# A change to a kernel

A Trainium2 kernel in raw Bass. Each change is traced through the code before it is run; then its result is given, and at the end why.

## The inputs

From the reference program:

~~~python
kernel_name = 'mk_flamingo_gated_d1_seqx_r4_1186a5'
~~~

The reference program's inputs, by name, type and shape:

~~~text
x: float32 [32, 256, 256]
ctx_2048: float32 [32, 77, 512]
g_xattn: float32 [1]
g_ffn: float32 [1]
L0_xattn_Wq: float32 [256, 1024]
L0_xattn_Wkv: float32 [512, 2048]
L0_xattn_null_kv: float32 [2, 64]
L0_xattn_Wout: float32 [1024, 256]
L0_xattn_ln_scale: float32 [256]
L0_xattn_ln_bias: float32 [256]
L0_ffn_Wr: float32 [256, 32]
L0_ffn_br: float32 [32]
L0_ffn_Wg_s: float32 [256, 128]
L0_ffn_bg_s: float32 [128]
L0_ffn_Wu_s: float32 [256, 128]
L0_ffn_bu_s: float32 [128]
L0_ffn_Wd_s: float32 [128, 256]
L0_ffn_bd_s: float32 [256]
L0_ffn_Wg: float32 [32, 256, 128]
L0_ffn_bg: float32 [32, 128]
L0_ffn_Wu: float32 [32, 256, 128]
L0_ffn_bu: float32 [32, 128]
L0_ffn_Wd: float32 [32, 128, 256]
L0_ffn_bd: float32 [32, 256]
~~~

## The kernel

This version passes the check below. Parts that the changes do not touch are left out, as marked.

~~~python
from contextlib import ExitStack
import concourse.bass as bass
from concourse import mybir
F32 = mybir.dt.float32
F32R = mybir.dt.float32r
I32 = mybir.dt.int32
U32 = mybir.dt.uint32
ACT = mybir.ActivationFunctionType
ALU = mybir.AluOpType
AX = mybir.AxisListType
P = 128
B, N, D = 32, 256, 256
M, CTX = 77, 512
J = M + 1
HEADS, DH = 16, 64
INNER = HEADS * DH
PAIRS = HEADS // 2
HP = PAIRS // 2
TT = N // P
DC, CC = D // P, CTX // P
T = B * N
SCALE = DH ** -0.5
LN_EPS, OUT_EPS = 1e-5, 1e-6
ROUTED, TOPK = 32, 8
I = 128
EW = 2 * DC * I + D
PACKED = EW + 2
LOWEST = -3.0e38
PAGE = 512
PQ = PAGE // P
PAGES = T * TOPK // PAGE + ROUTED
OPENED = PAGES - 1
ROW = D + ROUTED
FILLS = PAGES // 4
DENSE = T // PAGE
ROUNDS = DENSE + OPENED
DEPTH = 4
XT = 3
ONES = slice(3 * ROUTED, 3 * ROUTED + 2)
CG, CBLOCKS = 8, 2
CGROUPS = B // CG
CROWS = CG * M
CBATCHES = CG // CBLOCKS
CCOLS = CROWS // CBLOCKS
CTILES = -(-CROWS // P)
CRING = ["K00", "K01", "C4"] + [f"K0{i}" for i in range(2, PAIRS)] + [f"K1{i}" for i in range(PAIRS)] + [
    "V00", "V01", "V10", "V11", "C0", "V20", "V21", "C1", "V30", "V31", "C2", "V40", "V41", "C3"]
CBANK = 8
PIECE, STAGES = 1024, 4
COLS = PIECE // CC
CTURN = -(-len(CRING) // CBANK) * CBANK
KPART = 2
KSLOTS = 3
VSLOTS = 2
RING = ["X", "N2", "Oa", "T0a", "Ob", "T1a", "L", "Q0", "T1b", "Q1", "PV0a", "PV0b", "R", "T2a", "T3a", "Q2", "T3b", "Q3",
        "PV1a", "PV1b"]
BANK = {"X": 1, "N2": 2, "Oa": 3, "T0a": 0, "Ob": 3, "T1a": 1, "L": 2, "Q0": 0, "T1b": 1, "Q1": 2, "PV0a": 1, "PV0b": 0, "R": 3,
        "T2a": 2, "T3a": 1, "Q2": 0, "T3b": 3, "Q3": 2, "PV1a": 1, "PV1b": 0}
NBANK = 4
EVICTED = [n for n in RING if n[0] not in "OLR"]
UNITS = 2 * TT
REST = J - DH
BUFFERS = 3
FLIGHT = 4
LAST_PICKS = 8
ROUTE_AFTER = {"T1a": ["logits", "top", "mask"], "PV0b": ["placed"], "T3a": ["affinity"], "T3b": ["opened", "page", "moved"],
               "Q3": ["slot"], "PV1a": ["key"], "PV1b": ["weight"]}
ROUTE = ["biased", "logits", "top", "without_top", "mask", "placed", "next_end", "divisor", "affinity", "picked", "total",
         "total_safe", "opened", "over", "page", "total_inv", "moved", "owner", "page_shift", "over_shift", "cursor", "grown",
         "slot", "scaled_inv", "key", "page_end", "top_key", "weight", "kept"]
def runs(name, b):
    if name in ("N2", "L", "R"):
        return 2 <= b <= B + 1
    if name[0] == "O":
        return 1 <= b <= B
    return 0 <= b < B if name[0] in "TP" else -1 <= b < B - 1
def fills_by(b):
    return 0 if b < 0 else min(FILLS, 3 * (b + 1), 9 + 2 * (b - 2), 13 + (b - 4))
def nth(names, name, b):
    return (b + 1) * len(names) + (names.index(name) + 1)
def split_product(eng, out, left, right, start=True, stop=True):
    eng.matmul(out, left[0], right[0], start=start, stop=False)
    eng.matmul(out, left[1], right[0], start=False, stop=False)
    return eng.matmul(out, left[0], right[1], start=False, stop=stop)
def routed(name, b):
    return (b - 2) * len(ROUTE) + ROUTE.index(name) + 1
def iterations(step):
    for b in range(-2, B + 2):
        step(b, b % 2, b // 2)
def counted(names, semaphore):
    left_out = [0]
    def skip():
        left_out[0] += 1
    def signal(instruction):
        instruction.then_inc(semaphore, 1 + left_out[0])
        left_out[0] = 0
    return skip, signal
def context_phase(nc, ctx, dram, wq, wo, first_x):
    def sb(name, shape, dt=F32):
        return ctx.enter_context(nc.sbuf_tensor(name, shape, dt))
    def sem(name):
        return ctx.enter_context(nc.semaphore(name))
    ident = sb("ident0", [P, P])
    wkv = [sb(f"wkv_{s}", [P, CC, 2 * INNER], F32R) for s in "hl"]
    stage = [sb(f"stage{i}", [P, PIECE]) for i in range(STAGES)]
    rows = sb("ctx_rows", [P, CTILES, CTX])
    ctxT = [sb(f"ctxT_{s}", [P, CC, CROWS], F32R) for s in "hl"]
    keys = [[sb(f"keys{i}_{s}", [P, CBATCHES, KPART, 2 * J], F32R) for s in "hl"] for i in range(KSLOTS)]
    null_k = sb("null_k", [P, 1])
    values = [sb(f"values{i}", [P, 2, INNER], F32R) for i in range(VSLOTS)]
    banks = [ctx.enter_context(nc.psum_tensor(f"bank{i}", [P, 512], F32)) for i in range(CBANK)]
    w_loaded = [sem(f"w_loaded{i}") for i in range(STAGES)]
    w_hi, w_lo, made = sem("w_hi"), sem("w_lo"), sem("made0")
    rows_loaded = [sem(f"ctx_rows_loaded{t}") for t in range(CTILES)]
    keys_stored = [sem(f"keys_stored{i}") for i in range(KSLOTS)]
    values_stored = [sem(f"values_stored{i}") for i in range(VSLOTS)]
    full, hi, lo = sem("full"), sem("hi"), sem("lo")
    null_loaded, keys_zeroed, null_hi = sem("null_loaded"), sem("keys_zeroed"), sem("null_hi")
    pieces = [(dram["Wkv"].rearrange("(c p) n -> p c n", p=P)[:, :, j:j + COLS], [w[:, :, j:j + COLS] for w in wkv], 1.0)
              for j in range(0, 2 * INNER, COLS)]
    pieces += [(dram["Wq"][c * P:(c + 1) * P, :], [w[:, c, :] for w in wq], SCALE) for c in range(DC)]
    of_piece = PIECE // D
    pieces += [(dram["Wout"].rearrange("(c p) n -> p c n", p=P)[:, q:q + of_piece, :], [w[:, q:q + of_piece, :] for w in wo], 1.0)
               for q in range(0, PAIRS, of_piece)]
    def staged(i):
        shape = pieces[i][1][0].shape
        s = stage[i % STAGES][:, :]
        return s.rearrange("p (c n) -> p c n", c=shape[1]) if len(shape) == 3 else s
    ctx_rows = dram["ctx"].rearrange("b m c -> (b m) c")
    keys_out = [dram[f"keys_{s}"].rearrange("b p f -> p b f") for s in "hl"]
    def size(t):
        return min(P, CROWS - t * P)
    def bank(name):
        return banks[CRING.index(name) % CBANK]
    def made_in(name, g):
        return g < CGROUPS - 1 if name in ("C0", "C1", "C2", "C3") else g >= 0
    def at(names, name, g):
        return (g + 1) * len(names) + names.index(name) + 1
    def key_unit(name, g):
        return PAIRS // KPART * (g * CBLOCKS + int(name[1])) + int(name[2]) // KPART
    halves = [(slice(0, DH), 0), (slice(DH, P), J)]
    def value_unit(name, g):
        return g * CTILES + int(name[1])
# ... lines 144 to 146 left out
            def load_rows(t, g):
                sp.dma_start(rows[0:size(t), t, :], ctx_rows[g * CROWS + t * P:g * CROWS + t * P + size(t), :]).then_inc(rows_loaded[t], 16)
            def load_piece(i):
                if i >= STAGES:
                    sp.wait_ge(w_lo, i - STAGES + 1)
                sp.dma_start(staged(i), pieces[i][0]).then_inc(w_loaded[i % STAGES], 16)
# ... lines 153 to 198 left out
        def _(pool):
            pool.memset(ident[:, :], 0.0).then_inc(made, 1)
            pool.wait_ge(made, 1)
            pool.affine_select(out=ident[:, :], in_=ident[:, :], compare_op=ALU.not_equal, fill=1.0, base=0,
                               pattern=[[-1, P]], channel_multiplier=1).then_inc(made, 1)
            for slot in keys:
                for tile in slot:
                    last = pool.memset(tile[:, :, :, :].rearrange("p b q j -> p (b q j)").bitcast(F32), 0.0)
            last.then_inc(keys_zeroed, 1)
# ... lines 208 to 210 left out
            def split_high(i):
                _, dst, factor = pieces[i]
                act.wait_ge(w_loaded[i % STAGES], 16 * (i // STAGES + 1))
                act.activation(dst[0], staged(i), ACT.Copy, scale=factor).then_inc(w_hi, 1)
# ... lines 215 to 259 left out
            def split_low(i):
                _, dst, factor = pieces[i]
                dve.wait_ge(w_hi, i + 1)
                dve.scalar_tensor_tensor(out=dst[1], in0=staged(i), scalar=factor, in1=dst[0].bitcast(F32),
                                         op0=ALU.mult, op1=ALU.subtract).then_inc(w_lo, 1)
# ... lines 265 to 305 left out
            def free(name, g):
                i, step = CRING.index(name) - CBANK, g
                while True:
                    if i < 0:
                        i, step = i + CTURN, step - 1
                    if step < -1:
                        return
                    if i < len(CRING) and made_in(CRING[i], step):
                        pe.wait_ge(lo, at(CRING, CRING[i], step))
                        return
                    i -= CBANK
            def step(g):
                for name in CRING:
                    if not made_in(name, g):
                        skip()
                        continue
                    free(name, g)
                    ps, i = bank(name), int(name[1])
                    if name[0] == "C":
                        ahead = 0 if name == "C4" else 1
                        pe.wait_ge(rows_loaded[i], 16 * (g + ahead + 1))
                        for c in range(CC):
                            last = pe.transpose(ps[:, c * P:c * P + size(i)], rows[0:size(i), i, c * P:(c + 1) * P],
                                                ident[0:size(i), 0:size(i)])
                    elif name[0] == "K":
                        if name[2] == "0":
                            pe.wait_ge(lo, at(CRING, "C4", g) if i else at(CRING, "C3", g - 1))
                        if g == 0 and i == 0:
                            pe.wait_ge(w_lo, int(name[2]) * P // COLS + 1)
                        col = int(name[2]) * P
                        for c in range(CC):
                            last = split_product(pe, ps[:, 0:CCOLS], [w[:, c, col:col + P] for w in wkv],
                                                 [t[:, c, i * CCOLS:(i + 1) * CCOLS] for t in ctxT], c == 0, c == CC - 1)
                    else:
                        if name == "V00" and g == 0:
                            pe.wait_ge(w_lo, 2 * CC)
                        col = INNER + int(name[2]) * 512
                        for c in range(CC):
                            last = split_product(pe, ps[0:size(i), :], [t[:, c, i * P:i * P + size(i)] for t in ctxT],
                                                 [w[:, c, col:col + 512] for w in wkv], c == 0, c == CC - 1)
                    signal(last)
            pe.wait_ge(made, 2)
            for g in range(-1, CGROUPS):
                step(g)
def weight_views(w):
    return (w[:, 0:DC * I].rearrange("p (c i) -> p c i", c=DC), w[:, DC * I:2 * DC * I].rearrange("p (c i) -> p c i", c=DC),
            w[:, 2 * DC * I:EW])
def attention_phase(nc, ctx, dram, wq, wo, opened_by, rows, kept_index, ahead):
    def sb(name, shape, dt=F32):
        return ctx.enter_context(nc.sbuf_tensor(name, shape, dt))
    def sem(name):
        return ctx.enter_context(nc.semaphore(name))
    ident = sb("ident", [P, P])
    scale_row = sb("scale_row", [P, D])
    bias_row = sb("bias_row", [P, D])
    gate = sb("gate", [P, 2])
    blank = sb("blank", [P, PQ, ROW])
    null_v = sb("null_v", [1, DH])
    null_rows = sb("null_rows", [1, 2, 2, DH], F32R)
    x_in = sb("x_in", [P, TT, D])
    x_res = sb("x_res", [P, TT, D])
    xn = sb("xn", [P, TT, D])
    xnT = [sb(f"xnT_{s}", [P, DC, N], F32R) for s in "hl"]
    kT = [sb(f"kT_{s}", [P, PAIRS, 2 * J], F32R) for s in "hl"]
    v_main = [sb(f"v_main{i}", [P, 2, PAIRS, P], F32R) for i in range(2)]
    v_rest = [sb(f"v_rest{i}", [P, 2, 2, HP, P], F32R) for i in range(2)]
    qT = [sb(f"qT_{s}", [P, PAIRS, N], F32R) for s in "hl"]
    outT = [sb(f"outT_{s}", [P, PAIRS, N], F32R) for s in "hl"]
    exps = [sb(f"exps{i}", [P, PAIRS, J]) for i in range(2)]
    probs = [sb(f"probs{i}", [P, PAIRS * J]) for i in range(2)]
    minus_max = [sb(f"minus_max{u}", [P, PAIRS]) for u in range(UNITS)]
    row_sum = [sb(f"row_sum{u}", [P, PAIRS]) for u in range(UNITS)]
    row_inv = [sb(f"row_inv{u}", [P, PAIRS]) for u in range(UNITS)]
    stats = [sb(f"stats{i}", [P, TT, 6]) for i in range(3)]
    mean_var = [sb(f"mean_var{i}", [P, TT, 2]) for i in range(3)]
    minus_half = sb("minus_half", [P, TT])
    eps_col = [sb(f"eps_col{i}", [P, TT]) for i in range(3)]
    minus_mean = [sb(f"minus_mean{i}", [P, TT]) for i in range(3)]
    var_eps = [sb(f"var_eps{i}", [P, TT]) for i in range(3)]
    rstd = [sb(f"rstd{i}", [P, TT]) for i in range(3)]
    shift = [sb(f"shift{i}", [P, TT]) for i in range(3)]
    z = sb("z", [P, TT, D])
    x1 = [sb(f"x1_{i}", [P, TT, D]) for i in range(2)]
    x2T = [sb(f"x2T_{s}", [P, DC, N], F32R) for s in "hl"]
    router = sb("router_raw", [P, DC, ROUTED])
    router_w = sb("router_split", [P, DC, 2, ROUTED], F32R)
    router_bias = sb("router_bias", [P, ROUTED])
    shared = sb("shared", [P, EW])
    bias_rows = sb("bias_rows", [3 * ROUTED, D])
    shared_row = sb("shared_row", [1, D])
    shared_row_split = [sb(f"shared_row_{s}", [1, D], F32R) for s in "hl"]
    before = sb("before", [P, P], F32R)
    every = sb("every", [P, P], F32R)
    triangle = sb("triangle", [P, P])
    gate2 = sb("gate2", [P, 2])
    logits = sb("logits", [P, TT, ROUTED])
    exp_logits = sb("exp_logits", [P, TT, ROUTED])
    divisor = sb("divisor", [P, TT, ROUTED])
    affinity = sb("affinity", [P, TT, ROUTED])
    picked = sb("picked", [P, TT, ROUTED])
    top = sb("top", [P, TT, TOPK])
    without_top = sb("without_top", [P, TT, ROUTED])
    mask = sb("mask", [P, TT, ROUTED], F32R)
    total = sb("total", [P, TT])
    total_safe = sb("total_safe", [P, TT])
    total_inv = sb("total_inv", [P, TT])
    scaled_inv = sb("scaled_inv", [P, TT])
    ones = sb("ones", [P, ROUTED])
    cursor = sb("cursor", [P, ROUTED])
    page_end = sb("page_end", [P, ROUTED])
    placed = sb("placed", [P, TT, ROUTED])
    next_end = sb("next_end", [P, ROUTED])
    opened = sb("opened", [P, ROUTED])
    page = [sb(f"page{i}", [P, ROUTED]) for i in range(2)]
    moved = sb("moved", [P, ROUTED])
    page_shift = sb("page_shift", [P, ROUTED])
    over = sb("over", [P, TT, ROUTED])
    over_shift = sb("over_shift", [P, TT, ROUTED])
    slot = sb("slot", [P, TT, ROUTED])
    key = sb("key", [P, TT, ROUTED])
    top_key = sb("top_key", [P, TT, TOPK])
    grown = sb("grown", [P, ROUTED])
    pT = [sb(f"pT_{s}", [P, HP + 1, N], F32R) for s in "hl"]
    sim = [ctx.enter_context(nc.psum_tensor(f"sim{i}", [P, 2, 512], F32)) for i in range(2)]
    ring = [ctx.enter_context(nc.psum_tensor(f"ring{i}", [P, 512], F32)) for i in range(NBANK)]
    const_loaded, zeroed, made = sem("const_loaded"), sem("zeroed"), sem("made")
    null_loaded, null_hi, null_lo, null_placed = sem("null_v_loaded"), sem("null_v_hi"), sem("null_v_lo"), sem("null_v_placed")
    gate_ready, rows_ready = sem("gate_ready"), sem("rows_ready")
    x_loaded, res_loaded = sem("x_loaded"), sem("res_loaded")
    keys_loaded = sem("keys_loaded")
    values_loaded = [sem(f"values_loaded{i}") for i in range(2)]
    x1_stored = [sem(f"x1_stored{i}") for i in range(2)]
    weights_stored, scattered = ([sem(f"{n}{i}") for i in range(BUFFERS)] for n in ("weights_stored", "scattered"))
    x2_stored = sem("x2_stored")
    route_made, routing_set, blank_made = sem("route_made"), sem("routing_set"), sem("blank_made")
    filled = [sem(f"filled{i}") for i in range(FLIGHT)]
    ahead_loaded, shared_gated, shared_hi, x2_ahead = sem("ahead_loaded"), sem("shared_gated"), sem("shared_hi"), sem("x2_ahead")
    shared_row_ready, stack_cleared, stack_placed = sem("shared_row_ready"), sem("stack_cleared"), sem("stack_placed")
    router_hi, router_lo, exp_logits_done = sem("router_hi"), sem("router_lo"), sem("exp_logits_done")
    ring_full, ring_hi, ring_lo = sem("ring_full"), sem("ring_hi"), sem("ring_lo")
    sim_full, max_done, exp_done = sem("sim_full"), sem("max_done"), sem("exp_done")
    inv_done, probs_ready = sem("inv_done"), sem("probs_ready")
    stats_done, aggregated, var_done, eps_done, rstd_done, shift_done, applied = (
        [sem(f"{n}{i}") for i in range(3)] for n in ("stats_done", "aggregated", "var_done", "eps_done", "rstd_done", "shift_done", "applied"))
    biased, scaled, summed = sem("biased"), sem("scaled"), sem("summed")
    x_tiles = dram["x"].rearrange("b (t p) d -> b p t d", p=P)
    x1_tiles = dram["x1"].rearrange("(b t p) d -> b p t d", t=TT, p=P)
    x2_cols = [dram[f"x2T_{s}"].rearrange("c p n -> p c n") for s in "hl"]
    weight_tiles = dram["weights"].rearrange("(b t p) e -> b p t e", t=TT, p=P)
    def main_values(batch, part, pair):
        return v_main[batch % 2][:, part, pair, :]
    def rest_values(batch, part, half, pair):
        return v_rest[batch % 2][0:PAIRS * REST, part, half, pair, :]
    def buffer(batch):
        return rows[batch % BUFFERS]
    def bank(name):
        return ring[BANK[name]]
    def scores(u):
        return sim[u % 2][:, :, 0:4 * J].rearrange("p a (h j) -> p a h j", j=J)
    def destination(name):
        ps = bank(name)
        by_two = ps[:, :].rearrange("p (c n) -> p c n", c=2)
        if name in ("X", "N2"):
            return by_two, [t[:, :, :] for t in (xnT if name == "X" else x2T)]
        if name in ("T1b", "T3b"):
            return ps[0:PAIRS * REST, 0:N], [t[0:PAIRS * REST, HP, :] for t in pT]
        if name[0] == "T":
            tt = int(name[1]) % 2
            return ps[:, :].rearrange("p (h n) -> p h n", h=4), [t[:, 0:HP, tt * P:(tt + 1) * P] for t in pT]
        if name[0] == "Q":
            q = 2 * int(name[1])
            return by_two, [t[:, q:q + 2, :] for t in qT]
        q = HP * int(name[2]) + 2 * "ab".index(name[3])
        return by_two, [t[:, q:q + 2, :] for t in outT]
    with nc.Block() as block:
        @block.sync
        def _(sp):
            def load_keys(batch):
                for part, name in zip(kT, ("keys_h", "keys_l")):
                    sp.dma_start(part[:, :, :].rearrange("p q j -> p (q j)").bitcast(F32), dram[name][batch]).then_inc(keys_loaded, 16)
            def load_values(batch):
                of_batch = dram["values"][batch * M:(batch + 1) * M, :]
                by_pair = of_batch.rearrange("m (a s d) -> m a s d", s=2, d=DH)
                by_head = of_batch.rearrange("m (a h d) -> m a h d", h=PAIRS, d=DH)
                main = v_main[batch % 2][:, :, :, :].rearrange("p s q d -> p (s q) d")
                rest = v_rest[batch % 2][:, :, :, :, :].rearrange("p s f q d -> p (s f) q d")
                for s in range(2):
                    sp.dma_start(main[s * DH:(s + 1) * DH, :, s * DH:(s + 1) * DH].bitcast(F32),
                                 by_pair[0:DH, :, s, :]).then_inc(values_loaded[batch % 2], 16)
                for head in range(PAIRS):
                    col = head % 2 * DH
                    sp.dma_start(rest[head * REST:(head + 1) * REST - 1, :, head // 2, col:col + DH].bitcast(F32),
                                 by_head[DH:M, :, head, :]).then_inc(values_loaded[batch % 2], 16)
            def fill_pages(b, i):
# ... lines 500 to 517 left out
            def load_ahead():
                for dst, name in zip(weight_views(shared), ("Wg_s", "Wu_s", "Wd_s")):
                    src = dram[name] if name == "Wd_s" else dram[name].rearrange("(c p) i -> p c i", p=P)
                    sp.dma_start(dst, src).then_inc(ahead_loaded, 16)
                for i in range(3):
                    sp.dma_start(bias_rows[i * ROUTED:(i + 1) * ROUTED, :], dram["bd"]).then_inc(ahead_loaded, 16)
                sp.dma_start(shared_row[:, :], dram["bd_s"].unsqueeze(0)).then_inc(ahead_loaded, 16)
                with nc.allow_non_contiguous_dma(reason="two columns of 128 elements"):
                    for i, name in enumerate(("bg_s", "bu_s")):
                        sp.dma_start(ahead["shared_bias"][:, i:i + 1], dram[name].unsqueeze(1)).then_inc(ahead_loaded, 16)
            def place_shared_row():
                sp.wait_ge(shared_row_ready, 1)
                sp.wait_ge(stack_cleared, 1)
                for i, part in enumerate(shared_row_split):
                    sp.dma_start(ahead["bias_stack"][3 * ROUTED + i:3 * ROUTED + i + 1, :].bitcast(F32), part[:, :].bitcast(F32)).then_inc(stack_placed, 16)
            def step(b, par, h):
# ... lines 534 to 565 left out
                if 0 <= b <= B - 2:
                    sp.wait_ge(sim_full, UNITS * (b + 1))
                    load_keys(b + 1)
                if 2 <= b <= B + 1:
# ... lines 570 to 603 left out
            def prepare():
                for t in (*(v[:, :, :, :].rearrange("p s q d -> p (s q d)") for v in v_main),
                          *(v[:, :, :, :, :].rearrange("p s f q d -> p (s f q d)") for v in v_rest)):
                    last = pool.memset(t.bitcast(F32), 0.0)
                last.then_inc(zeroed, 1)
                pool.memset(blank[:, :, :], 0.0).then_inc(blank_made, 1)
# ... lines 610 to 622 left out
            def make_rstd(i, batch):
                pool.wait_ge(var_done[i], batch + 1)
                pool.tensor_tensor(var_eps[i][:, :], mean_var[i][:, :, 1], eps_col[i][:, :], ALU.add).then_inc(eps_done[i], 1)
                pool.wait_ge(eps_done[i], batch + 1)
                pool.tensor_tensor(rstd[i][:, :], var_eps[i][:, :], minus_half[:, :], ALU.pow).then_inc(rstd_done[i], 1)
                pool.wait_ge(rstd_done[i], batch + 1)
                pool.tensor_tensor(shift[i][:, :], minus_mean[i][:, :], rstd[i][:, :], ALU.mult).then_inc(shift_done[i], 1)
            def scatter(b, picks):
                batch = b - 3
                for k in picks:
                    at = batch * TT * TOPK + k
                    pool.indirect_dma_start(dram["pages"], bass.IndirectOffsetOnAxis(ap=kept_index[:, at:at + 1].bitcast(U32), axis=0),
                                            buffer(batch)[:, k // TOPK, :], None).then_inc(scattered[batch % BUFFERS], 16)
# ... lines 636 to 682 left out
        def _(act):
            skip, signal = counted(EVICTED, ring_hi)
            def prepare():
                act.wait_ge(const_loaded, 96)
                act.activation(gate[:, 1:2], gate[:, 0:1], ACT.Tanh).then_inc(gate_ready, 1)
                act.activation(gate2[:, 1:2], gate2[:, 0:1], ACT.Tanh).then_inc(gate_ready, 1)
                act.activation(router_w[:, :, 0, :], router[:, :, :], ACT.Copy).then_inc(router_hi, 1)
            def exp(u, b, first=0, end=PAIRS):
                if first == 0:
                    act.wait_ge(max_done, UNITS * b + u + 1)
                    if UNITS * b + u >= 2:
                        act.wait_ge(probs_ready, UNITS * b + u - 1)
                for h in range(first, end):
                    last = act.activation(exps[u % 2][:, h, :], scores(u)[:, h // 4, h % 4, :], ACT.Exp,
                                          bias=minus_max[u][:, h:h + 1], accum_out=row_sum[u][:, h:h + 1])
                if end == PAIRS:
                    last.then_inc(exp_done, 1)
            def high(name, b):
                if not runs(name, b):
                    return skip()
                act.wait_ge(ring_full, nth(RING, name, b))
                if name == "N2" and b >= 3:
                    act.wait_ge(x2_stored, 32 * (b - 2))
                src, dst = destination(name)
                signal(act.activation(dst[0], src, ACT.Copy))
            def apply(i, out, src, batch):
                act.wait_ge(shift_done[i], batch + 1)
                for t in range(TT):
                    last = act.activation(out[:, t, :], src(t), ACT.Identity, bias=shift[i][:, t:t + 1], scale=rstd[i][:, t:t + 1])
                last.then_inc(applied[i], 1)
            def step(b, par, h):
                here = 0 <= b <= B - 1
                if b == -2:
                    act.wait_ge(null_loaded, 16)
                    act.activation(null_rows[:, 0, :, :], null_v[:, :].unsqueeze(1).broadcast_to([1, 2, DH]), ACT.Copy).then_inc(null_hi, 1)
                if b == 0:
                    prepare()
                if b == B + 1:
                    act.wait_ge(shared_gated, 1)
                    act.activation(ahead["shared_split"][0][:, :], shared[:, :], ACT.Copy).then_inc(shared_hi, 1)
                    act.wait_ge(stack_cleared, 1)
                    act.activation(ahead["bias_stack"][0:3 * ROUTED, :], bias_rows[:, :], ACT.Copy).then_inc(shared_hi, 1)
                    act.activation(shared_row_split[0][:, :], shared_row[:, :], ACT.Copy).then_inc(shared_hi, 1)
                if -1 <= b <= B - 2:
                    if b >= 0:
                        act.wait_ge(ring_full, nth(RING, "X", b - 1))
                    apply(0, xn, lambda t: rows[0][:, t, 0:D] if b == -1 else x_in[:, t, :], b + 1)
                if here:
                    exp(0, b)
                    exp(1, b)
                if b < -1:
                    return
                for name in EVICTED:
                    high(name, b)
                    if name == "N2" and here:
                        exp(2, b)
                    if name == "T0a" and here:
                        exp(3, b, 0, PAIRS // 2)
                    if name == "T1a" and here:
                        exp(3, b, PAIRS // 2, PAIRS)
                    if name == "Q1" and 2 <= b <= B + 1:
                        act.wait_ge(route_made, routed("logits", b))
                        act.activation(exp_logits[:, :, :], logits[:, :, :], ACT.Exp, scale=-1.0).then_inc(exp_logits_done, 1)
                    if name == "Q1" and 1 <= b <= B:
                        act.wait_ge(ring_full, nth(RING, "Ob", b))
                        if b >= 2:
                            act.wait_ge(summed, b - 1)
                        apply(1, z, lambda t: bank("Ob")[:, t * D:(t + 1) * D], b - 1)
                    if name == "Q3" and 1 <= b <= B:
                        if b - 1 >= BUFFERS:
                            act.wait_ge(scattered[(b - 1) % BUFFERS], 16 * TT * TOPK * ((b - 1) // BUFFERS))
                        apply(2, buffer(b - 1)[:, :, 0:D], lambda t: x1[1 - par][:, t, :], b - 1)
            iterations(step)
        @block.vector
        def _(dve):
            skip, signal = counted(EVICTED, ring_lo)
            def prepare():
                dve.wait_ge(gate_ready, 2)
                for row in (scale_row, bias_row):
                    dve.tensor_scalar(row[:, :], row[:, :], gate[:, 1:2], None, ALU.mult).then_inc(rows_ready, 1)
                dve.wait_ge(router_hi, 1)
                dve.tensor_tensor(router_w[:, :, 1, :], router[:, :, :], router_w[:, :, 0, :].bitcast(F32), ALU.subtract).then_inc(router_lo, 1)
            def maximum(u, b):
                dve.wait_ge(sim_full, UNITS * b + u + 1)
                dve.tensor_reduce(minus_max[u][:, :].rearrange("p (a h) -> p a h", a=2), scores(u), AX.X,
                                  ALU.max, negate=True).then_inc(max_done, 1)
            def normalise(u, b):
                n = UNITS * b + u
                dve.wait_ge(exp_done, n + 1)
                dve.reciprocal(row_inv[u][:, :], row_sum[u][:, :]).then_inc(inv_done, 1)
                dve.wait_ge(inv_done, n + 1)
                if n >= 2:
                    before_b, before_u = divmod(n - 2, UNITS)
                    dve.wait_ge(ring_full, nth(RING, "T1b" if before_u < 2 else "T3b", before_b))
                e, inv = exps[u % 2], row_inv[u][:, :].unsqueeze(2)
                main = probs[u % 2][:, 0:PAIRS * DH].rearrange("p (h j) -> p h j", j=DH)
                rest = probs[u % 2][:, PAIRS * DH:PAIRS * J].rearrange("p (h j) -> p h j", j=REST)
                dve.tensor_tensor(main, e[:, :, 0:DH], inv.broadcast_to([P, PAIRS, DH]), ALU.mult)
                dve.tensor_tensor(rest, e[:, :, DH:J], inv.broadcast_to([P, PAIRS, REST]), ALU.mult).then_inc(probs_ready, 1)
            def statistics(i, src, batch):
                if batch:
                    dve.wait_ge(applied[i], batch)
                for t in range(TT):
                    last = dve.bn_stats(stats[i][:, t, :], src(t))
                last.then_inc(stats_done[i], 1)
                dve.wait_ge(stats_done[i], batch + 1)
                for t in range(TT):
                    last = dve.bn_aggr(mean_var[i][:, t, :], stats[i][:, t, :])
                last.then_inc(aggregated[i], 1)
                dve.wait_ge(aggregated[i], batch + 1)
                dve.tensor_scalar(minus_mean[i][:, :], mean_var[i][:, :, 0], -1.0, None, ALU.mult).then_inc(var_done[i], 1)
            def each_tile(row):
                return row[:, :].unsqueeze(1).broadcast_to([P, TT, ROUTED])
            def made_by(step, b):
                dve.wait_ge(route_made, routed(step, b))
            def route(gap, b, par, h):
                if gap == "logits":
                    dve.wait_ge(ring_full, nth(RING, "L", b))
                    if b >= 3:
                        dve.wait_ge(exp_logits_done, b - 2)
                    parts = bank("L")[:, 0:2 * TT * ROUTED].rearrange("p (t a e) -> p a t e", t=TT, a=2)
                    dve.tensor_tensor(logits[:, :, :], parts[:, 0], router_bias[:, :].unsqueeze(1).broadcast_to([P, TT, ROUTED]),
                                      ALU.add).then_inc(route_made, 1)
                    made_by("biased", b)
                    dve.tensor_tensor(logits[:, :, :], parts[:, 1], logits[:, :, :], ALU.add).then_inc(route_made, 1)
                elif gap == "top":
                    made_by("logits", b)
                    for t in range(TT):
                        last = dve.max(top[:, t, :], logits[:, t, :])
                    last.then_inc(route_made, 1)
                elif gap == "mask":
                    made_by("top", b)
                    for t in range(TT):
                        last = dve.match_replace(without_top[:, t, :], top[:, t, :], logits[:, t, :], LOWEST)
                    last.then_inc(route_made, 1)
                    made_by("without_top", b)
                    dve.tensor_tensor(mask[:, :, :], logits[:, :, :], without_top[:, :, :], ALU.not_equal).then_inc(route_made, 1)
                elif gap == "affinity":
                    dve.wait_ge(exp_logits_done, b - 1)
                    dve.tensor_scalar(divisor[:, :, :], exp_logits[:, :, :], 1.0, None, ALU.add).then_inc(route_made, 1)
                    made_by("divisor", b)
                    dve.reciprocal(affinity[:, :, :], divisor[:, :, :]).then_inc(route_made, 1)
                    made_by("affinity", b)
                    dve.tensor_tensor(picked[:, :, :], affinity[:, :, :], mask[:, :, :].bitcast(F32), ALU.mult).then_inc(route_made, 1)
                    made_by("picked", b)
                    dve.tensor_reduce(total[:, :], picked[:, :, :], AX.X, ALU.add).then_inc(route_made, 1)
                elif gap == "placed":
                    if b == 2:
                        dve.wait_ge(routing_set, 8)
                    dve.wait_ge(ring_full, nth(RING, "R", b))
                    dve.tensor_tensor(placed[:, :, :], bank("R")[:, 0:TT * ROUTED].rearrange("p (t e) -> p t e", t=TT),
                                      each_tile(cursor), ALU.add).then_inc(route_made, 1)
                    dve.tensor_tensor(next_end[:, :], bank("R")[:, TT * ROUTED:(TT + 1) * ROUTED], cursor[:, :],
                                      ALU.add).then_inc(route_made, 1)
                elif gap == "opened":
                    made_by("total", b)
                    dve.tensor_scalar(total_safe[:, :], total[:, :], 1e-9, None, ALU.add).then_inc(route_made, 1)
                    made_by("next_end", b)
                    dve.tensor_tensor(opened[:, :], next_end[:, :], page_end[:, :], ALU.is_gt).then_inc(route_made, 1)
                    dve.tensor_tensor(over[:, :, :], placed[:, :, :], each_tile(page_end), ALU.is_ge).then_inc(route_made, 1)
                elif gap == "page":
                    made_by("opened", b)
                    dve.tensor_tensor_scan(page[par][:, :], ones[:, :], opened[:, :], page[1 - par][:, ROUTED - 1:ROUTED],
                                           ALU.mult, ALU.add).then_inc(route_made, 1)
                    dve.reciprocal(total_inv[:, :], total_safe[:, :]).then_inc(route_made, 1)
                elif gap == "moved":
                    made_by("page", b)
# ... lines 850 to 877 left out
                    dve.tensor_tensor(buffer(b - 2)[:, :, D:ROW], picked[:, :, :],
                                      scaled_inv[:, :].unsqueeze(2).broadcast_to([P, TT, ROUTED]), ALU.mult).then_inc(route_made, 1)
                    made_by("top_key", b)
                    dve.tensor_scalar(kept_index[:, (b - 2) * TT * TOPK:(b - 1) * TT * TOPK].rearrange("p (t k) -> p t k", t=TT),
                                      top_key[:, :, :], -1.0, None, ALU.add).then_inc(route_made, 1)
            def low(name, b):
                if not runs(name, b):
                    return skip()
                dve.wait_ge(ring_hi, nth(EVICTED, name, b))
                src, dst = destination(name)
                signal(dve.tensor_tensor(dst[1], src, dst[0].bitcast(F32), ALU.subtract))
            def step(b, par, h):
                here, routes = 0 <= b <= B - 1, 2 <= b <= B + 1
                if b == -1:
                    dve.wait_ge(null_hi, 1)
                    dve.tensor_tensor(null_rows[:, 1, :, :], null_v[:, :].unsqueeze(1).broadcast_to([1, 2, DH]),
                                      null_rows[:, 0, :, :].bitcast(F32), ALU.subtract).then_inc(null_lo, 1)
                if b == 0:
                    prepare()
                if b == B + 1:
                    dve.wait_ge(ahead_loaded, 144)
                    down = shared[:, 2 * DC * I:EW]
                    dve.tensor_scalar(shared_row[:, :], shared_row[:, :], gate2[0:1, 1:2], None, ALU.mult)
                    dve.tensor_scalar(down, down, gate2[:, 1:2], None, ALU.mult).then_inc(shared_gated, 1)
                    dve.wait_ge(shared_hi, 3)
                    dve.tensor_tensor(ahead["shared_split"][1][:, :], shared[:, :],
                                      ahead["shared_split"][0][:, :].bitcast(F32), ALU.subtract)
                    low_rows = slice(2 * ROUTED, 3 * ROUTED)
                    dve.tensor_tensor(ahead["bias_stack"][low_rows, :], bias_rows[low_rows, :],
                                      ahead["bias_stack"][low_rows, :].bitcast(F32), ALU.subtract)
                    dve.tensor_tensor(shared_row_split[1][:, :], shared_row[:, :], shared_row_split[0][:, :].bitcast(F32),
                                      ALU.subtract).then_inc(shared_row_ready, 1)
                if here:
                    maximum(0, b)
                    maximum(1, b)
                    normalise(0, b)
                    maximum(2, b)
                    normalise(1, b)
                    maximum(3, b)
                for name in EVICTED if b >= -1 else ():
                    low(name, b)
                    if name == "T3b" and 1 <= b <= B:
                        dve.wait_ge(summed, b)
                        statistics(2, lambda t: x1[1 - par][:, t, :], b - 1)
                    if name == "T0a" and 1 <= b <= B:
                        dve.wait_ge(ring_full, nth(RING, "Ob", b))
                        statistics(1, lambda t: bank("Ob")[:, t * D:(t + 1) * D], b - 1)
                    if name in ROUTE_AFTER and routes:
                        for part in ROUTE_AFTER[name]:
                            route(part, b, par, h)
                    if name == "T1b" and here:
                        normalise(2, b)
                    if name == "Q1" and here:
                        normalise(3, b)
                    if name == "Q3" and b <= B - 3:
                        dve.wait_ge(x_loaded, 16 * (b + 2))
                        statistics(0, lambda t: x_in[:, t, :], b + 2)
                if b == -2:
                    statistics(0, lambda t: rows[0][:, t, 0:D], 0)
            iterations(step)
        @block.tensor
        def _(pe):
            skip, signal = counted(RING, ring_full)
            def similarity(u, b):
                n = UNITS * b + u
                pe.wait_ge(ring_lo, nth(EVICTED, "Q3", b - 1))
                pe.wait_ge(keys_loaded, 32 * (b + 1))
                if n >= 2:
                    pe.wait_ge(exp_done, n - 1)
                tt, half = u % 2, u // 2
                for i in range(HP):
                    pair = half * HP + i
                    last = split_product(pe, sim[u % 2][:, i // 2, (i % 2) * 2 * J:(i % 2 + 1) * 2 * J],
                                         [t[:, pair, tt * P:(tt + 1) * P] for t in qT], [t[:, pair, :] for t in kT])
                last.then_inc(sim_full, 1)
            def accumulate(out, products):
                for k, (left, right) in enumerate(products):
                    last = split_product(pe, out, left, right, start=k == 0, stop=k == len(products) - 1)
                return last
            def free(name, b):
                i, at = RING.index(name) - 1, b
                while at >= -1:
                    if i < 0:
                        i, at = i + len(RING), at - 1
                    elif BANK[RING[i]] == BANK[name] and runs(RING[i], at):
                        held = RING[i]
                        if held[0] == "O":
                            pe.wait_ge(applied[1], at)
                        elif held == "L":
                            pe.wait_ge(route_made, routed("logits", at))
                        elif held == "R":
                            pe.wait_ge(route_made, routed("next_end", at))
                        else:
                            pe.wait_ge(ring_lo, nth(EVICTED, held, at))
                        return
                    else:
                        i -= 1
            def output(name, b, par, h):
                if not runs(name, b):
                    return skip()
                if name != "Ob":
                    free(name, b)
                ps = bank(name)
                if name == "X":
                    pe.wait_ge(applied[0], b + 2)
                    for c in range(DC):
                        for t in range(TT):
                            last = pe.transpose(ps[:, c * N + t * P:c * N + (t + 1) * P], xn[:, t, c * P:(c + 1) * P], ident[:, :])
                elif name in ("T1b", "T3b"):
                    first = int(name[1]) - 1
                    pe.wait_ge(probs_ready, UNITS * b + first + 2)
                    for tt in range(TT):
                        last = pe.transpose(ps[0:PAIRS * REST, tt * P:(tt + 1) * P], probs[tt][:, PAIRS * DH:PAIRS * J], ident[:, :])
                elif name[0] == "T":
                    u = int(name[1])
                    pe.wait_ge(probs_ready, UNITS * b + u + 1)
                    for i in range(HP):
                        last = pe.transpose(ps[:, i * P:(i + 1) * P], probs[u % 2][:, i * P:(i + 1) * P], ident[:, :])
                elif name[0] == "Q":
                    pe.wait_ge(ring_lo, nth(EVICTED, "X", b))
                    for i in range(2):
                        col = (2 * int(name[1]) + i) * P
                        last = accumulate(ps[:, i * N:(i + 1) * N],
                                          [([w[:, c, col:col + P] for w in wq], [t[:, c, :] for t in xnT]) for c in range(DC)])
                elif name[0] == "P":
                    half = int(name[2])
                    pe.wait_ge(values_loaded[par], 16 * (2 + PAIRS) * (h + 1))
                    if b == 0:
                        pe.wait_ge(null_placed, 32 * PAIRS)
                    pe.wait_ge(ring_lo, nth(EVICTED, f"T{2 * half + 1}b", b))
                    for i in range(2):
                        pair = 2 * "ab".index(name[3]) + i
                        last = accumulate(ps[:, i * N:(i + 1) * N],
                                          [([main_values(b, part, HP * half + pair) for part in range(2)], [t[:, pair, :] for t in pT]),
                                           ([rest_values(b, part, half, pair) for part in range(2)], [t[0:PAIRS * REST, HP, :] for t in pT])])
                elif name[0] == "O":
                    pe.wait_ge(ring_lo, nth(EVICTED, "PV1b", b - 1))
# ... lines 1015 to 1045 left out
            def step(b, par, h):
                here = 0 <= b <= B - 1
                if here:
                    similarity(0, b)
                    similarity(1, b)
                for name in RING if b >= -1 else ():
                    output(name, b, par, h)
                    if name == "Oa" and here:
                        similarity(2, b)
                        similarity(3, b)
            iterations(step)
def xT_ahead(wq):
    return [[w[:, :, i * PAGE:(i + 1) * PAGE] for w in wq] for i in range(INNER // PAGE)]
def expert_phase(nc, ctx, dram, opened_by, rows, kept_index, ahead, wq):
    def sb(name, shape, dt=F32):
        return ctx.enter_context(nc.sbuf_tensor(name, shape, dt))
    def sem(name):
        return ctx.enter_context(nc.semaphore(name))
# ... lines 1064 to 1088 left out
    xps = ctx.enter_context(nc.psum_tensor("xps", [P, DC, PAGE], F32))
    gu = [[ctx.enter_context(nc.psum_tensor(f"{n}{i}", [P, PAGE], F32)) for n in ("gate_ps", "up_ps")] for i in range(2)]
    yps = ctx.enter_context(nc.psum_tensor("yps", [P, PQ, D], F32))
# ... lines 1092 to 1118 left out
    LAG = first_turn + ROUTED // DEPTH + 2
    left = range(turns - LAG, B)
    def opened_pages(batch):
        return ROUTED - 1 + (batch + 1) * N * TOPK // PAGE
    def moved_by(turn, s, k):
        return turn + (s + k) // DEPTH, (s + k) % DEPTH
    def exists(turn, s, k):
        if not isinstance(turn, int):
            return True
        return 0 <= DEPTH * turn + s + k < ROUNDS
    def is_dense(turn):
        return isinstance(turn, int) and turn < first_turn
    def is_first_page(turn):
        return isinstance(turn, int) and turn == first_turn
    def number(turn, s):
        return DEPTH * turn + s
    def page_of(turn, s):
        return DEPTH * (turn - first_turn) + s
    def rounds(step):
        for n in range(ROUNDS):
            turn, s = n // DEPTH, n % DEPTH
            step(turn, s, turn - LAG if turn >= LAG else None)
    def is_zero(batch):
        return isinstance(batch, int) and batch == 0
    def slot(batch, t):
        return TT * (batch % 2) + t
    def x1_rows(s):
        return parts[s // 2][:, PQ * (s % 2):PQ * (s % 2 + 1), :]
    with nc.Block() as block:
        @block.sync
        def _(sp):
            def load_x2(n):
                if n >= XT:
                    sp.wait_ge(up_full, n - XT + 1)
                for cols, part in zip(x2_cols, xT[n % XT]):
                    sp.dma_start(part[:, :, :].bitcast(F32), cols[:, :, n * PAGE:(n + 1) * PAGE]).then_inc(xT_loaded[n % XT], 16)
            def load_weights(n):
                if n >= DEPTH:
                    sp.wait_ge(x_full, DC * (n - DEPTH + 1))
                sp.dma_start(weights[n % DEPTH][:, :, 0:ROUTED], weight_tiles[n]).then_inc(weights_loaded[n % DEPTH], 16)
# ... lines 1159 to 1169 left out
            def load_x1(n):
                s = n % DEPTH
                if n >= DEPTH:
                    sp.wait_ge(dve_out, n - DEPTH + 1)
                sp.dma_start(x1_rows(s), x1_tiles[n]).then_inc(x1_loaded[s], 16)
            def store(turn, s):
                n = number(turn, s)
                if is_dense(turn):
                    sp.wait_ge(dve_out, n + 1)
                    sp.dma_start(dense_tiles[n], y[s][:, :, :]).then_inc(stored[s], 16)
                else:
                    sp.wait_ge(act_out, n - DENSE + 1)
                    sp.dma_start(result_rows[page_of(turn, s)], y[s][:, :, :]).then_inc(stored[s], 16)
            def load_dense(batch, t):
                if not is_zero(batch):
                    sp.wait_ge(combined[t], batch)
                sp.dma_start(parts[slot(batch, t)][:, TOPK, :], dense_rows[batch, t]).then_inc(dense_loaded[t], 16)
            def store_out(batch, t):
                sp.wait_ge(combined[t], batch + 1)
                sp.dma_start(out_tiles[batch, t], out_rows[t][:, :]).then_inc(out_stored[t], 16)
# ... lines 1190 to 1271 left out
            def w_high(turn, s):
                act.wait_ge(w_loaded[s], 16 * (turn - first_turn + 1))
                if not is_first_page(turn):
                    act.wait_ge(down_full, 2 * (number(turn, s) - DEPTH + 1))
                act.activation(w_split[s][0][:, :], w_raw[s][:, 0:EW], ACT.Copy).then_inc(w_hi, 1)
            def evict(turn, s):
                m = number(turn, s)
                act.wait_ge(row_ready, m - DENSE + 1)
                act.wait_ge(stored[s], 16 * turn)
                for q in range(PQ):
                    if q % 2 == 0:
                        act.wait_ge(down_full, 2 * m + 1 + q // 2)
                    last = act.activation(y[s][:, q, :], yps[:, q, :], ACT.Copy, scale=row_weight[s][:, q:q + 1])
                last.then_inc(act_out, 1)
# ... lines 1286 to 1309 left out
        def _(dve):
            def x_low(turn, s):
                m = number(turn, s)
                if is_dense(turn):
                    dve.wait_ge(x_hi, DC * (m + 1))
                    low_rows = slice(ROUTED, 2 * ROUTED)
                    dve.tensor_tensor(weightT[s][low_rows, :], xps[low_rows, 0, :], weightT[s][low_rows, :].bitcast(F32),
                                      ALU.subtract).then_inc(x_lo, DC)
# ... lines 1318 to 1322 left out
            def spread(n):
                dve.wait_ge(weights_loaded[n % DEPTH], 16 * (n // DEPTH + 1))
                w = weights[n % DEPTH]
                dve.tensor_copy(w[:, :, ROUTED:3 * ROUTED].rearrange("p q (a e) -> p q a e", a=2),
                                w[:, :, 0:ROUTED].unsqueeze(2).broadcast_to([P, PQ, 2, ROUTED])).then_inc(weights_spread, 1)
            def w_low(turn, s):
                dve.wait_ge(w_hi, page_of(turn, s) + 1)
                dve.tensor_tensor(w_split[s][1][:, :], w_raw[s][:, 0:EW], w_split[s][0][:, :].bitcast(F32), ALU.subtract).then_inc(w_lo, 1)
            def evict(turn, s):
                m = number(turn, s)
                dve.wait_ge(x1_loaded[s], 16 * (turn + 1))
                dve.wait_ge(down_full, 2 * (m + 1))
                if turn > 0:
                    dve.wait_ge(stored[s], 16 * turn)
                for a in range(0, PQ, 2):
                    last = dve.tensor_tensor(y[s][:, a:a + 2, :], yps[:, a:a + 2, :], x1_rows(s)[:, a:a + 2, :], ALU.add)
                last.then_inc(dve_out, 1)
            def weigh(turn, s):
                j = page_of(turn, s)
                dve.wait_ge(rows_loaded[s], 16 * (turn - first_turn + 1))
                dve.scalar_tensor_tensor(out=pick[:, :, :], in0=expert_no[:, :].unsqueeze(1).broadcast_to([P, PQ, ROUTED]),
                                         scalar=owner[:, bass.ds(j, 1)], in1=xin[s][:, :, D:ROW],
                                         op0=ALU.is_equal, op1=ALU.mult).then_inc(picked, 1)
                dve.wait_ge(picked, j + 1)
                dve.tensor_reduce(row_weight[s][:, :], pick[:, :, :], AX.X, ALU.add).then_inc(row_ready, 1)
            def sum_half(batch, t):
                part = parts[slot(batch, t)]
                dve.wait_ge(parts_loaded[slot(batch, t)], 16 * TOPK * (batch // 2 + 1))
                dve.tensor_tensor(part[:, 0:4, :], part[:, 0:4, :], part[:, 4:8, :], ALU.add).then_inc(added, 1)
# ... lines 1352 to 1362 left out
            def combine(batch, s):
                if s >= 2:
                    (sum_half if s == 2 else sum_rest)(batch, 0)
                elif not is_zero(batch):
                    (sum_half if s == 0 else sum_rest)(batch - 1, 1)
# ... lines 1368 to 1424 left out
        def _(pe):
# ... lines 1426 to 1462 left out
            def down(turn, s):
# ... lines 1464 to 1473 left out
                for q in range(PQ):
                    cols = slice(q * P, (q + 1) * P)
                    last = split_product(pe, yps[:, q, :], [h[:, cols] for h in hid[s % 2]], [t[:, 2 * DC * I:EW] for t in w],
                                         start=True, stop=not is_dense(turn))
# ... lines 1478 to 1500 left out
def layer(nc, dram):
    with ExitStack() as across:
        def sb(name, shape, dt=F32):
            return across.enter_context(nc.sbuf_tensor(name, shape, dt))
# ... lines 1505 to 1511 left out
        with ExitStack() as weights:
            wo = [weights.enter_context(nc.sbuf_tensor(f"wo_{s}", [P, PAIRS, D], F32R)) for s in "hl"]
# ... lines 1514 to 1519 left out
INPUTS = {"x": "x", "ctx_2048": "ctx", "g_xattn": "g_xattn", "g_ffn": "g_ffn", "L0_xattn_Wq": "Wq", "L0_xattn_Wkv": "Wkv",
          "L0_xattn_null_kv": "null_kv", "L0_xattn_Wout": "Wout", "L0_xattn_ln_scale": "ln_scale", "L0_xattn_ln_bias": "ln_bias",
          **{f"L0_ffn_{n}": n for n in ("Wr", "br", "Wg_s", "bg_s", "Wu_s", "bu_s", "Wd_s", "bd_s", "bd")}}
def kernel(**inputs):
# ... lines 1524 to 1533 left out
    for name, array in arrays.items():
        dram[name[3:]] = nc.dram_tensor(name, array.shape, F32, kind="ExternalInput").ap()
    dram["out"] = nc.dram_tensor("out_dram", (B, N, D), F32, kind="ExternalOutput").ap()
    dram["x1"] = nc.dram_tensor("x1_dram", (T, D), F32, kind="Internal").ap()
    for part in "hl":
        dram[f"keys_{part}"] = nc.dram_tensor(f"keys_{part}_dram", (B, P, PAIRS * 2 * J), F32, kind="Internal").ap()
        dram[f"x2T_{part}"] = nc.dram_tensor(f"x2T_{part}_dram", (DC, P, T), F32, kind="Internal").ap()
    dram["values"] = nc.dram_tensor("values_dram", (B * M, 2 * INNER), F32, kind="Internal").ap()
    dram["weights"] = nc.dram_tensor("weights_dram", (T, ROUTED), F32, kind="Internal").ap()
    dram["pages"] = nc.dram_tensor("pages_dram", (PAGES * PAGE, ROW), F32, kind="Internal").ap()
    dram["dense"] = nc.dram_tensor("dense_dram", (T, D), F32, kind="Internal").ap()
    dram["results"] = nc.dram_tensor("results_dram", (PAGES * PAGE, D), F32, kind="Internal").ap()
# ... lines 1546 to 1548 left out
~~~

## The check

Each version is built for the chip and then run in the instruction-level simulator with its race detector on. The run must end, and the outputs must be finite and agree with the reference within bounds. A version can fail by a data race, a semaphore race, a deadlock, NaN or inf, wrong values, a read of memory that it has not written, or a refusal by the build. The simulator fills memory that was never written with NaN and refuses most reads of bytes that still belong to an earlier tile.

## Change 1, to the kernel above

~~~diff
--- before.py
+++ after.py
@@ -60,6 +60,7 @@
 EVICTED = [n for n in RING if n[0] not in "OLR"]
 UNITS = 2 * TT
 REST = J - DH
+SUMS = slice(512 - PAIRS, 512)
 BUFFERS = 3
 FLIGHT = 4
 LAST_PICKS = 8
@@ -374,7 +375,6 @@
     exps = [sb(f"exps{i}", [P, PAIRS, J]) for i in range(2)]
     probs = [sb(f"probs{i}", [P, PAIRS * J]) for i in range(2)]
     minus_max = [sb(f"minus_max{u}", [P, PAIRS]) for u in range(UNITS)]
-    row_sum = [sb(f"row_sum{u}", [P, PAIRS]) for u in range(UNITS)]
     row_inv = [sb(f"row_inv{u}", [P, PAIRS]) for u in range(UNITS)]
     stats = [sb(f"stats{i}", [P, TT, 6]) for i in range(3)]
     mean_var = [sb(f"mean_var{i}", [P, TT, 2]) for i in range(3)]
@@ -428,6 +428,7 @@
     pT = [sb(f"pT_{s}", [P, HP + 1, N], F32R) for s in "hl"]
     sim = [ctx.enter_context(nc.psum_tensor(f"sim{i}", [P, 2, 512], F32)) for i in range(2)]
     ring = [ctx.enter_context(nc.psum_tensor(f"ring{i}", [P, 512], F32)) for i in range(NBANK)]
+    row_sum = [sim[u % 2][:, 0, SUMS] for u in range(UNITS)]
     const_loaded, zeroed, made = sem("const_loaded"), sem("zeroed"), sem("made")
     null_loaded, null_hi, null_lo, null_placed = sem("null_v_loaded"), sem("null_v_hi"), sem("null_v_lo"), sem("null_v_placed")
     gate_ready, rows_ready = sem("gate_ready"), sem("rows_ready")
@@ -769,7 +770,7 @@
             def normalise(u, b):
                 n = UNITS * b + u
                 dve.wait_ge(exp_done, n + 1)
-                dve.reciprocal(row_inv[u][:, :], row_sum[u][:, :]).then_inc(inv_done, 1)
+                dve.reciprocal(row_inv[u][:, :], row_sum[u]).then_inc(inv_done, 1)
                 dve.wait_ge(inv_done, n + 1)
                 if n >= 2:
                     before_b, before_u = divmod(n - 2, UNITS)
@@ -943,7 +944,7 @@
                 pe.wait_ge(ring_lo, nth(EVICTED, "Q3", b - 1))
                 pe.wait_ge(keys_loaded, 32 * (b + 1))
                 if n >= 2:
-                    pe.wait_ge(exp_done, n - 1)
+                    pe.wait_ge(inv_done, n - 1)
                 tt, half = u % 2, u // 2
                 for i in range(HP):
                     pair = half * HP + i
~~~

### Trace

1. The hunks in order.
- `SUMS = slice(512 - PAIRS, 512)`: PAIRS is 8, so columns 504 to 511.
- The SBUF tensors `row_sum{u}` are removed, four of [128, 8] fp32.
- `row_sum[u] = sim[u % 2][:, 0, SUMS]`: a PSUM view in the first bank of `sim0` or `sim1`. Units 0 and 2 share bytes, as do 1 and 3.
- `normalise`: the reciprocal's input is `row_sum[u]`, now PSUM.
- `similarity`: `exp_done >= n - 1` becomes `inv_done >= n - 1`.

2. Names and shapes. `sim[...]` with the integer 0 gives a [128, 8] view. `row_sum[u][:, h:h + 1]` in `exp` slices it to [128, 1], h from 0 to 7, columns 504 to 511. The assignment stands after `sim` is allocated, and `PAIRS` is defined above `SUMS`. SBUF shrinks. PSUM stays at four `sim` banks plus four `ring` banks.

3. Do the sums overlap scores? `scores` takes `0:4 * J`, with J = 78, so columns 0 to 311. The matmuls of pair i write `(i % 2) * 156` to at most 311. The gap 312 to 503 lies between, so neither reads nor writes touch 504 and up.

4. Is each operand legal? ScalarE writes a 4-byte fp32 accumulator into PSUM; the Trainium skill's activation tables page says that PSUM operands and the accumulator output work for any table, and fp32 meets the PSUM write rule. It does not state the accumulator's own destination rule separately. The reciprocal has one PSUM input and an SBUF output, within VectorE's limit of one PSUM tensor input.

5. Who writes the sums before the first read? At b=0, u=0, eight activations write columns 504 to 511, the last increments `exp_done` to 1, and the reciprocal waits `exp_done >= 1`. Every column has been written by then. Unit 3 splits its exps at T0a (h 0 to 3) and T1a (h 4 to 7), and only the second half increments, under `if end == PAIRS`.

6. Can a later unit overwrite sums not yet read? `exp(2, 0)` waits `probs_ready >= 1`. `normalise(0, 0)` raises that only after its wait on `inv_done >= 1`, so the reciprocal is complete. For `exp(0, 1)`, n=4, the wait is `probs_ready >= 3`, which is unit 2's normalisation. For `exp(3, 31)`, n=127, it is `probs_ready >= 126`, which covers n=125. Sharing bytes by parity is therefore ordered.

7. Can PE write the bank while VectorE reads the sums? `similarity(2, 0)`, n=2, waits `inv_done >= 1`, the reciprocal of n=0. Middle: n=4b+1 waits `inv_done >= 4b`, the reciprocal of n=4b-1, same parity. Last: n=127 waits 126, unit 125. The old wait alone would have permitted a collision with the reciprocal; the new one excludes it.

8. What went with the removed wait? It protected the exps' reads of scores. `inv_done >= n - 1` follows from `dve.wait_ge(exp_done, n + 1)` in `normalise` for unit n-2, so those reads stay covered, and so does `maximum` of that unit, which the exps themselves waited for through `max_done`.

9. Other engine pairs on one `sim` bank: `maximum(n)` precedes `exp(n)` by `max_done`, and the reciprocal of n follows `exp_done`. `maximum(n + 2)` waits for `sim_full` of n+2, itself behind `inv_done`. While ScalarE works in one `sim`, VectorE may be in the other, which is another bank pair. Consecutive activations are on one engine, and their accumulator columns are disjoint from the scores being read.

10. Does `start=True` damage sums? It clears written-bits across the bank, not data. The sums are written after that unit's matmuls and read before unit n+2's, so no matmul intervenes, and nothing accumulates onto those columns.

11. Does the new wait close a cycle? VectorE order: maximum 0, 1, normalise 0, maximum 2, normalise 1, maximum 3.
- `similarity(2, b)` needs normalise 0, whose reciprocal waits for `exp(0)`, fed by `similarity(0)` and `maximum(0)`, and stands behind `maximum(1)`, fed by `similarity(1)`, which PE issues before `similarity(2)`.
- `maximum(2)` then needs `similarity(2)`, already free.
- `similarity(3, b)` needs normalise 1's reciprocal, behind `maximum(2)`, satisfied by PE's preceding `similarity(2)`. Normalise 0's later wait is for T3b of b-1, issued earlier on PE.
- `similarity(0, b+1)` needs normalise 2 of b at T1b, and `similarity(1, b+1)` needs normalise 3 at Q1. Their waits are on T1b of b for n-2 of units 0 and 1, which PE emits before the next step, and on exps at N2, T0a and T1a. The lows before them need ring entries of step b only.
No wait points forward.

12. Semaphore values: `inv_done` is raised only by VectorE, once per unit, monotonically. PE at n=0 and 1 skips the wait. The unprinted part of `step` is not needed for these counts.

13. Weighing: no fault was met. The riskiest new access is the reciprocal's read of columns 504 to 511 against the next same-parity matmuls, closed by `pe.wait_ge(inv_done, n - 1)`; reuse by exps is closed by `probs_ready`. The remaining doubt is the accumulator's PSUM destination. The forecast is a pass.

Verdict before the run: it passes the check (chance of passing: 87 in 100).

### Result

The version passed the check. It also gave the right result on a Trainium2 chip.

## Why change 1 passed

A near version failed with a data race:

~~~text
PsumBankConflict: PSUM bank conflict (core 0): PE WRITE(sim0) and the earlier DVE READ(sim0) both use PSUM bank 0, partitions 0-31, and nothing orders them: the earlier instruction is DVE instruction #228 and engine PE is only synchronized with DVE instructions through #226.
Prior Instruction I-8899 : DVE Reciprocal wait:S[exp_done]>=1 out=[dt.float32@row_inv0_set:[[8, 128], [1, 8]]] in=[dt.float32@sim0_set+504:[[1024, 128], [1, 8]]]  update:S[inv_done]++1
[cut]
~~~

From that version to this one:

~~~diff
--- before.py
+++ after.py
@@ -945,5 +945,5 @@
                 pe.wait_ge(keys_loaded, 32 * (b + 1))
                 if n >= 2:
-                    pe.wait_ge(exp_done, n - 1)
+                    pe.wait_ge(inv_done, n - 1)
                 tt, half = u % 2, u // 2
                 for i in range(HP):
~~~

The move puts the softmax sums into columns 504 to 511 of the first bank of `sim0` and `sim1`, so the reciprocal in `normalise` becomes a VectorE read of a bank that PE later rewrites. The place where this could most easily break is `similarity` for unit n, which writes the bank whose sums unit n-2 left. `pe.wait_ge(inv_done, n - 1)` holds it back until the reciprocal of unit n-2 has completed. That reciprocal itself waits for `exp_done`, so the scores of unit n-2 have also been read by then.

The near version keeps `pe.wait_ge(exp_done, n - 1)`. That wait says only that the exps have finished; the reciprocal starts on the same event. Its message names this pair: PE WRITE(sim0) against the earlier DVE Reciprocal reading `sim0_set+504`, in PSUM bank 0, with PE synchronized with DVE only through #226 while the read is #228. The columns do not overlap, since the matmuls end at column 311, but the message objects to the shared bank and partitions, and the PSUM page says the same: collisions go by bank and quadrant, not by address.

Reuse of the sums by the exps of unit n+2 is ordered separately, by `act.wait_ge(probs_ready, UNITS * b + u - 1)`.

The trace in hindsight. The forecast was right. Step 7 decided it: it took the reciprocal as a new reader of the bank and found that the old wait "would have permitted a collision", which the near version's message confirms.

Step 11 holds: PE emits T1b of b before the next step, and normalise 2 and 3 run after `low("T1b", b)`, so T1b's `ring_full` has already arrived when they wait for it. No cycle arises.

The doubt in steps 4 and 13 about an accumulator output in PSUM is settled by the run on a chip, which gave the right result.

To carry over. When a small result moves into spare columns of a PSUM bank that matmuls rewrite, check that the next matmul into that bank waits for the last reader of the result, not merely for its writer; disjoint columns do not help.
